# A change to a kernel

A Trainium2 kernel in raw Bass. Each change is traced through the code before it is run; then its result is given, and at the end why.

## The inputs

From the reference program:

~~~python
kernel_name = 'mk_audio_tower_d1_tok_audfeat512_r4_7a560d'
~~~

The reference program's inputs, by name, type and shape:

~~~text
x: float32 [8, 750, 128]
L0_tok_W: float32 [128, 640]
L0_tok_b: float32 [128]
L0_tok_gamma: float32 [128]
L0_tok_beta: float32 [128]
L0_attn_Wq: float32 [128, 128]
L0_attn_bq: float32 [128]
L0_attn_Wk: float32 [128, 128]
L0_attn_bk: float32 [128]
L0_ffn_pos_w: float32 [128, 1, 3]
L0_ffn_pos_b: float32 [128]
L0_ffn_qkv_w: float32 [384, 128]
L0_ffn_qkv_b: float32 [384]
L0_ffn_wo_w: float32 [128, 128]
L0_ffn_wo_b: float32 [128]
~~~

## The kernel

This version passes the check below. Parts that the changes do not touch are left out, as marked.

~~~python
from contextlib import ExitStack
import concourse.bass as bass
from concourse import mybir
P = 128
F32 = mybir.dt.float32
BF16 = mybir.dt.bfloat16
ALU = mybir.AluOpType
ACT = mybir.ActivationFunctionType
AX = mybir.AxisListType
S_AT = (15, 18, 21, 24, 27, 30)
P_AT = tuple(j + 4 for j in S_AT)
A_AT = tuple(j + 5 for j in S_AT)
FRONT = {(8, "G"): "h_rows0", (9, "F"): "h_rows1", (12, "F"): "xn_cols0", (12, "G"): "xn_cols1",
         (13, "F"): "q0", (13, "G"): "q1", (14, "F"): "k0", (14, "G"): "k1"}
for _t in range(6):
    FRONT |= {(S_AT[_t], "F"): f"S0.{_t}", (S_AT[_t], "G"): f"S1.{_t}",
              (P_AT[_t], "F"): f"P0.{_t}", (P_AT[_t], "G"): f"P1.{_t}", (A_AT[_t], "F"): f"A0.{_t}"}
Y_AT = A_AT[-1] + 1
FRONT |= {(Y_AT + 2, "F"): "y_cols0", (Y_AT + 2, "G"): "y_cols1", (Y_AT + 4, "F"): "qh0", (Y_AT + 4, "G"): "qh1",
          (Y_AT + 5, "F"): "kh0", (Y_AT + 5, "G"): "kh1", (Y_AT + 6, "F"): "v0", (Y_AT + 6, "G"): "v1"}
END = {(53, "F"): "o_cols0", (53, "G"): "o_cols1", (54, "F"): "out0", (54, "G"): "out1"}
FRONT_NO = {name: n for n, (_, name) in enumerate(sorted(FRONT.items()))}
END_NO = {name: n for n, (_, name) in enumerate(sorted(END.items()))}
FIRST, LAST_PERIOD = 8, 56
def audio_tower_kernel(nc: bass.Bass, x, tok_W, tok_b, tok_gamma, tok_beta, attn_Wq, attn_bq, attn_Wk, attn_bk,
                       pos_w, pos_b, qkv_w, qkv_b, wo_w, wo_b, out):
    B, T, C = x.shape
    TAPS = tok_W.shape[1] // C
    N = T - TAPS + 1
    H2 = N // 2
    NT = -(-N // P)
    NP = NT * P
    LAST = N - (NT - 1) * P
    XR = T // NT
    HEADS = 8
    D = C // HEADS
    DA = D + 1
    SCALE = float(C) ** -0.5
    EPS = 1e-5
    WEIGHT_LOADS = 16
    TPB = HEADS * NT
    BIG = float(2.0 ** 80)
    assert N == 2 * H2 and XR * NT == T and C == P and H2 <= 512 and NT == 6 and B % 2 == 0
    PAIRS = ((0, 0), (0, 1), (0, 2), (1, 0), (1, 1), (2, 0))
    RQ = len(PAIRS) * D
    NF, NE = len(FRONT), len(END)
    qk_parts = nc.dram_tensor("qk_parts", [B, 2, 3, C, NP], BF16, kind="Internal").ap()
    def front_no(fb, name):
        n = FRONT_NO[name]
        return n if isinstance(fb, int) and fb == 0 else (NF + NE) * fb - NE + n
    def end_no(b, name):
        before = 0 if isinstance(b, int) and b == B - 1 else NF
        return (NF + NE) * (b + 1) - NE + before + END_NO[name]
    with ExitStack() as ctx:
        def sb(name, shape, dt=F32):
            return ctx.enter_context(nc.sbuf_tensor(name, shape, dt))
        def sem(name):
            return ctx.enter_context(nc.semaphore(name))
        pair = [ctx.enter_context(nc.psum_tensor(f"pair{i}", [P, 2, 512], F32)) for i in range(4)]
        ident = sb("ident", [P, P])
        ident_bf = sb("ident_bf", [P, P], BF16)
# ... lines 62 to 92 left out
        h2 = sb("h2", [P, NT, P])
# ... lines 94 to 103 left out
        neg_max = sb("neg_max", [P, 1])
        prob = sb("prob", [P, NP])
        row_sum = sb("row_sum", [P, 1])
        row_inv = sb("row_inv", [P, 1])
        probT = sb("probT", [P, NT, P])
        att = sb("att", [P, P])
        yn = sb("yn", [P, NT, P])
# ... lines 111 to 115 left out
        rem = sb("rem", [P, 2, N])
        parts = sb("parts", [P, 2, 3, NP], BF16)
        v_rows = sb("v_rows", [P, NT, P])
        v_aug = sb("v_aug", [P, NT, HEADS, DA])
        stack = sb("stack", [P, 2, 2, NP], BF16)
        v_head = sb("v_head", [P, 2, NT, DA])
        top_a = sb("top_a", [P, 2, 8])
        top_b = sb("top_b", [P, 2, 8])
        rest = sb("rest", [P, 2, H2])
        shift = sb("shift", [P, 2, RQ + 1], BF16)
        pen = sb("pen", [P, 2, NP], BF16)
        wT = sb("wT", [P, 2, 2, 3 * P])
        o_raw = sb("o_raw", [P, B, NT, HEADS * DA])
# ... lines 129 to 135 left out
        s_mem = sem("memsets_done")
# ... lines 137 to 149 left out
        s_full = sem("job_done")
        s_drain = sem("job_copied_out")
# ... lines 152 to 158 left out
        s_yn = sem("yn_ready")
        s_nmax = sem("attn_max")
        s_prob = sem("attn_probs")
        s_rinv = sem("attn_inverse")
# ... lines 163 to 172 left out
        s_seen = sem("parts_seen")
        s_v = sem("values_ready")
        s_stack = [sem(f"stack{u}_loaded") for u in range(2)]
        s_vh = sem("v_head_ready")
        s_sc = sem("scores_ready")
        s_ta = sem("top_a_found")
        s_rest = sem("rest_ready")
        s_tb = sem("top_b_found")
        s_shift = sem("shift_ready")
        s_ones = sem("row_of_ones")
        s_row = sem("shift_row")
        s_rowc = sem("shift_row_in_stack")
        s_pen = sem("penalty_ready")
        s_st = sem("masked_scoresT")
        s_wT = sem("weightsT_ready")
        s_pv = sem("head_output")
        s_o = sem("o_raw_ready")
# ... lines 190 to 193 left out
        def halves(ap):
            return ap.rearrange("p (h n) -> p h n", h=2)
        def copied(eng, number):
            eng.wait_ge(s_drain, number + 1)
        def periods(eng_period, eng):
            for j in range(FIRST, TPB):
                eng_period(-1, j, front=0)
            for j in range(FIRST):
                eng_period(0, j, front=None)
            with eng.Fori(0, B - 1) as b:
                for j in range(FIRST, LAST_PERIOD):
                    eng_period(b, j, front=b + 1)
            for j in range(FIRST, LAST_PERIOD):
                eng_period(B - 1, j, front=None)
        def begun(b):
            return not (isinstance(b, int) and b < 0)
        def steps(b, j, lag):
            i = j - lag
            if isinstance(b, int) and (b < 0 or (b == 0 and i < 0) or (b == B - 1 and i >= TPB)):
                return None, None
            return i, b * TPB + i
        def job_bank(front, number):
            if isinstance(front, int):
                return pair[number // 2 % 2][:, number % 2, :], 4
            return pair[3][:, 0, :], 1
        def apart(ins):
            return ins.wait_op(s_id0, 2, "sem-ge")
        block = ctx.enter_context(nc.Block())
        @block.sync
# ... lines 223 to 290 left out
        def _(pool):
# ... lines 292 to 299 left out
            nc.gpsimd.affine_select(out=ident_bf[:], in_=ident_bf[:], compare_op=ALU.not_equal, fill=1.0,
                                    base=0, pattern=[[-1, P]], channel_multiplier=1).then_inc(s_id, 1)
            nc.gpsimd.memset(shift[:], 0.0).then_inc(s_mem, 1)
            nc.gpsimd.memset(real[:], 1.0).then_inc(s_mem, 1)
            nc.gpsimd.memset(neg_half[:], -0.5).then_inc(s_mem, 1)
            nc.gpsimd.memset(hb[:, N:NP], 0.0).then_inc(s_mem, 1)
            nc.gpsimd.memset(qT[:, N:NP], 0.0).then_inc(s_mem, 1)
            nc.gpsimd.memset(prob[:, N:NP], 0.0).then_inc(s_mem, 1)
            nc.gpsimd.memset(yT[:, 0:1], 0.0).then_inc(s_mem, 1)
            nc.gpsimd.memset(y2T[:, N:NP], 0.0).then_inc(s_mem, 1)
            nc.gpsimd.memset(parts[:, :, :, N:NP], 0.0).then_inc(s_mem, 1)
            nc.gpsimd.memset(pen[:, :, N:NP], 1.0).then_inc(s_mem, 1)
            nc.gpsimd.memset(v_aug[:, :, :, D:DA], 1.0).then_inc(s_mem, 1)
            pool.wait_ge(s_mem, 11)
            nc.gpsimd.affine_select(out=real[:], in_=real[:], compare_op=ALU.is_ge, fill=0.0, base=N - 1,
                                    pattern=[[-P, NT]], channel_multiplier=-1).then_inc(s_mem, 1)
            pool.wait_ge(s_w, 16 * WEIGHT_LOADS)
            nc.gpsimd.tensor_scalar(bq_s[:], vec[:, 3:4], SCALE, None, ALU.mult).then_inc(s_small, 1)
            nc.gpsimd.tensor_scalar(q2b_s[:], qkvb[:, 0, :], SCALE, None, ALU.mult).then_inc(s_small, 1)
            nc.gpsimd.tensor_scalar(posw1[:], posw[:, 1:2], 1.0, None, ALU.add).then_inc(s_small, 1)
            pool.wait_ge(s_bagg, 2)
            nc.gpsimd.tensor_tensor(tok_rstd[:], tok_ve[:], neg_half[:, 0:1], ALU.pow).then_inc(s_bpow, 1)
            pool.wait_ge(s_mem, 12)
            pool.wait_ge(s_small, 3)
            def front_ops(j, fb):
                for ln, at in ((0, 10), (1, Y_AT)):
                    if j == at:
                        pool.wait_ge(s_lmv, NT * (2 * fb + ln + 1))
                        apart(nc.gpsimd.tensor_scalar(ln_ve[:], ln_mv[:, :, 1], EPS, None, ALU.add)).then_inc(s_lve, 1)
                        pool.wait_ge(s_lve, 2 * fb + ln + 1)
                        nc.gpsimd.tensor_tensor(ln_pow[:], ln_ve[:], neg_half[:], ALU.pow).then_inc(s_lpow, 1)
                        pool.wait_ge(s_lpow, 2 * fb + ln + 1)
                        nc.gpsimd.tensor_tensor(ln_rstd[:], ln_pow[:], real[:], ALU.mult).then_inc(s_lrs, 1)
                if j in A_AT:
                    t = A_AT.index(j)
                    copied(pool, front_no(fb, f"A0.{t}"))
                    nc.gpsimd.tensor_tensor(h2[:, t, :], att[:], h1[:, t, :], ALU.add).then_inc(s_h2, 1)
                if j == Y_AT + 1:
                    pool.wait_ge(s_h2, NT * fb + NT)
                    for t in range(NT):
                        nc.gpsimd.tensor_tensor(hT[:, fb, P * t:P * (t + 1)], h2[:, t, :], wob_row[:], ALU.add
                                                ).then_inc(s_resid, 1)
                for w, name, at in ((0, "qh1", Y_AT + 5), (1, "kh1", Y_AT + 6)):
                    if j == at:
                        copied(pool, front_no(fb, name))
                        nc.gpsimd.tensor_tensor(rem[:, w, :], qf[:, w, :], parts[:, w, 0, 0:N], ALU.subtract
                                                ).then_inc(s_rem, 1)
                    if j == at + 1:
                        pool.wait_ge(s_rem, 2 * fb + w + 1)
                        pool.wait_ge(s_p2, 2 * fb + w + 1)
                        nc.gpsimd.tensor_tensor(parts[:, w, 2, 0:N], rem[:, w, :], parts[:, w, 1, 0:N], ALU.subtract
                                                ).then_inc(s_p3, 1)
                if j in (Y_AT + 8, Y_AT + 9):
                    f = j - Y_AT - 8
                    copied(pool, front_no(fb, "v1"))
                    if f == 0 and not isinstance(fb, int):
                        pool.wait_ge(s_vh, HEADS * fb)
                    for t in range(3 * f, 3 * f + 3):
                        nc.gpsimd.tensor_tensor(v_aug[:, t, :, 0:D], v_rows[:, t, :].rearrange("p (h d) -> p h d", d=D),
                                                vb_row[:].rearrange("p (h d) -> p h d", d=D), ALU.add).then_inc(s_v, 1)
            def period(b, j, front):
                i, n = steps(b, j, 1)
                if i is not None:
                    s = i % 2
                    if i % NT == 0:
                        u = (i // NT) % 2
                        if i % TPB == 0:
                            pool.wait_ge(s_v, NT * (b + i // TPB + 1))
                        if not (isinstance(b, int) and b == 0 and i < 2 * NT):
                            pool.wait_ge(s_pv, n - NT)
                        apart(nc.gpsimd.tensor_copy(v_head[:, u, :, :], v_aug[:, :, (i // NT) % HEADS, :])
                              ).then_inc(s_vh, 1)
                    pool.wait_ge(s_ta, n + 1)
                    if not (isinstance(b, int) and b == 0 and i < 2):
                        pool.wait_ge(s_row, n - 1)
                    apart(nc.gpsimd.tensor_scalar(shift[:, s, RQ:RQ + 1], top_a[:, s, 0:1], -1.0, None, ALU.mult)
                          ).then_inc(s_shift, 1)
                if front is not None:
                    front_ops(j, front)
                if begun(b) and j in (55,):
                    copied(pool, end_no(b, "out1"))
                    pool.wait_ge(s_out, 32 * b + 16)
                    for f in range(2):
                        nc.gpsimd.tensor_tensor(res[:, 3 * f:3 * f + 3, :].rearrange("p t c -> p (t c)"),
                                                proj[:, 3 * f:3 * f + 3, :].rearrange("p t c -> p (t c)"),
                                                hT[:, b, 3 * P * f:3 * P * (f + 1)], ALU.add).then_inc(s_res, 1)
            periods(period, pool)
        @block.tensor
        def _(pe):
            def mm(o, l, r, start=True, stop=True):
                return nc.tensor.matmul(o, lhsT=l, rhs=r, start=start, stop=stop, skip_group_check=True)
# ... lines 391 to 399 left out
            def tok(p, first):
                for u in range(2):
                    pe.wait_ge(s_xin[u], 16 * (p + 1))
                    if not first:
                        pe.wait_ge(s_xT, 2 * p + u - 1)
                    for t in range(NT):
                        last = nc.tensor.transpose(pair[u][:, t // 3, XR * (t % 3):XR * (t % 3 + 1)],
                                                   x_sb[0:XR, u, t, :], ident[0:XR, 0:XR])
                    last.then_inc(s_xps, 1)
                for u in range(2):
                    pe.wait_ge(s_xT, 2 * p + u + 1)
                    if not first:
                        pe.wait_ge(s_h, 2 * p + u - 1)
                    for f in range(2):
                        for c in range(TAPS):
                            last = mm(pair[2 + u][:, f, 0:H2], W_cols[:, c, :], xT[:, u, H2 * f + c:H2 * f + c + H2],
                                      c == 0, c == TAPS - 1)
                    last.then_inc(s_conv, 1)
            tok(0, True)
            with pe.Fori(1, B // 2) as p:
                tok(p, False)
            pe.wait_ge(s_xT, B)
            pe.wait_ge(s_h, B)
            obank = pair[3][:, 1, 0:DA]
            def turn(bank, blocks, src):
                for n, t in enumerate(blocks):
                    last = nc.tensor.transpose(bank[:, P * n:P * (n + 1)], src(t), ident[:])
                return last
            HALF = (range(0, 4), range(4, NT))
            def job(b, j, slot, front):
                if front is not None and (j, slot) in FRONT:
                    name, fb = FRONT[j, slot], front
                    number = front_no(fb, name)
                elif begun(b) and (j, slot) in END:
                    name, fb = END[j, slot], b
                    number = end_no(b, name)
                else:
                    return
                kind = name.split(".")[0][:-1]
                bank, in_turn = job_bank(front, number)
                if in_turn == 1 or name in ("q0", "S0.0") or kind == "A":
                    pe.wait_ge(s_drain, number)
                elif number >= in_turn:
                    pe.wait_ge(s_drain, number - in_turn + 1)
                half = int(name.split(".")[0][-1])
                t = int(name.split(".")[1]) if "." in name else None
                tokens = slice(H2 * half, H2 * (half + 1))
                if kind == "h_rows":
                    pe.wait_ge(s_hb, fb + 1)
                    last = turn(bank, HALF[half], lambda t: hb[:, P * t:P * (t + 1)])
                elif kind == "xn_cols":
                    pe.wait_ge(s_xn, fb + 1)
                    last = turn(bank, HALF[half], lambda t: xn[:, t, :])
                elif kind == "q":
                    last = mm(bank[:, 0:H2], Wq_sb[:], xnT[:, tokens])
                elif kind == "k":
                    last = mm(bank[:, 0:H2], Wk_sb[:], xnT[:, tokens])
                elif kind == "S":
                    last = mm(bank[:, 0:H2], qT[:, P * t:P * (t + 1)], kT[:, tokens])
                elif kind == "P":
                    pe.wait_ge(s_prob, NT * fb + t + 1)
                    last = turn(bank, HALF[half], lambda j: prob[:, P * j:P * (j + 1)])
                elif kind == "A":
                    for k in range(NT):
                        last = mm(bank[:, 0:P], probT[:, k, :], xn[:, k, :], k == 0, k == NT - 1)
                elif kind == "y_cols":
                    pe.wait_ge(s_yn, fb + 1)
                    last = turn(bank, HALF[half], lambda t: yn[:, t, :])
                elif kind in ("qh", "kh"):
                    pe.wait_ge(s_y2, fb + 1)
                    last = mm(bank[:, 0:H2], qkv_cols[:, ("qh", "kh").index(kind), :], y2T[:, tokens])
                elif kind == "v":
                    for n, k in enumerate(HALF[half]):
                        last = mm(bank[:, P * n:P * (n + 1)], y2T[:, P * k:P * (k + 1)], qkv_cols[:, 2, :])
                elif kind == "o_cols":
                    pe.wait_ge(s_on, fb + 1)
                    last = turn(bank, HALF[half], lambda t: o_n[:, t, :, :].rearrange("p h d -> p (h d)"))
                elif kind == "out":
                    for n, k in enumerate(HALF[half]):
                        last = mm(bank[:, P * n:P * (n + 1)], oT[:, P * k:P * (k + 1)], wo_cols[:])
                last.then_inc(s_full, 1)
            def period(b, j, front):
# ... lines 482 to 497 left out
                if i is not None:
                    s, u = i % 2, (i // NT) % 2
                    pe.wait_ge(s_rowc, n + 1)
                    pe.wait_ge(s_pen, n + 1)
                    if not (isinstance(b, int) and b == 0 and i < 1):
                        pe.wait_ge(s_wT, n)
                    for f in range(2):
                        o = pair[2][:, f, :]
                        for k in range(3):
# ... lines 507 to 509 left out
                               True, False)
                            last = mm(dst, pen[:, s, keys], neg_big[:], False, True)
                    last.then_inc(s_st, 1)
                job(b, j, "G", front)
                i, n = steps(b, j, 3)
                if i is not None and not (isinstance(b, int) and b == 0 and i < 1):
                    pe.wait_ge(s_o, n)
                i, n = steps(b, j, 1)
                if i is not None:
                    pe.wait_ge(s_shift, n + 1)
                    if not (isinstance(b, int) and b == 0 and i < 1):
                        pe.wait_ge(s_rowc, n)
                    mm(pair[3][0:RQ + 1, 1, P:2 * P], shift[:, i % 2, :], ident_bf[:]).then_inc(s_row, 1)
                i, n = steps(b, j, 3)
                if i is not None:
                    s, u = i % 2, (i // NT) % 2
                    if i % NT == 0:
                        pe.wait_ge(s_vh, b * HEADS + i // NT + 1)
                    pe.wait_ge(s_wT, n + 1)
                    for k in range(NT):
                        last = mm(obank, wT[:, s, k // 3, P * (k % 3):P * (k % 3 + 1)], v_head[:, u, k, :],
                                  k == 0, k == NT - 1)
                    last.then_inc(s_pv, 1)
            periods(period, pe)
        @block.scalar
        def _(act):
            act.wait_ge(s_wt, 2)
            nc.scalar.activation(W_cols[:, 0:3, :], pair[0][:, 0, 0:3 * P], ACT.Copy).then_inc(s_wc, 1)
            nc.scalar.activation(W_cols[:, 3:TAPS, :], pair[0][:, 1, 0:(TAPS - 3) * P], ACT.Copy).then_inc(s_wc, 1)
            nc.scalar.activation(qkv_cols[:], pair[1][:, 0, 0:3 * P], ACT.Copy).then_inc(s_wc, 1)
            nc.scalar.activation(wo_cols[:], pair[1][:, 1, 0:P], ACT.Copy).then_inc(s_wc, 1)
            def tok(p, first):
                for u in range(2):
                    act.wait_ge(s_xps, 2 * p + u + 1)
                    if not first:
                        act.wait_ge(s_conv, 2 * p + u - 1)
                    nc.scalar.activation(halves(xT[:, u, :]), pair[u][:, :, 0:T // 2], ACT.Copy).then_inc(s_xT, 1)
                for u in range(2):
                    act.wait_ge(s_conv, 2 * p + u + 1)
                    nc.scalar.activation(halves(hT[:, 2 * p + u, 0:N]), pair[2 + u][:, :, 0:H2], ACT.Relu,
                                         bias=vec[:, 0:1]).then_inc(s_h, 1)
            tok(0, True)
            with act.Fori(1, B // 2) as p:
                tok(p, False)
            act.wait_ge(s_bn, 1)
            act.wait_ge(s_small, 3)
            act.wait_ge(s_mem, 12)
            def copy_out(b, j, slot, front):
                if front is not None and (j, slot) in FRONT:
                    name, fb = FRONT[j, slot], front
                    number = front_no(fb, name)
                elif begun(b) and (j, slot) in END:
                    name, fb = END[j, slot], b
                    number = end_no(b, name)
                else:
                    return
                act.wait_ge(s_full, number + 1)
                bank, _ = job_bank(front, number)
                kind = name.split(".")[0][:-1]
                half = int(name.split(".")[0][-1])
                t = int(name.split(".")[1]) if "." in name else None
                tokens = slice(H2 * half, H2 * (half + 1))
                tiles = slice(4 * half, min(4 * half + 4, NT))
                width = P * (4, 2)[half]
                at = 4 * P * half
                wide, product = bank[:, 0:width], bank[:, 0:H2]
                if kind == "h_rows":
                    ins = nc.scalar.activation(h1[:, tiles, :], wide, ACT.Copy)
                elif kind == "xn_cols":
                    ins = nc.scalar.activation(xnT[:, at:at + width], wide, ACT.Copy)
                elif kind == "q":
                    ins = nc.scalar.activation(qT[:, tokens], product, ACT.Identity, bias=bq_s[:], scale=SCALE)
                elif kind == "k":
                    ins = nc.scalar.activation(kT[:, tokens], product, ACT.Identity, bias=vec[:, 4:5])
                elif kind == "S":
                    if half == 0 and not (isinstance(fb, int) and t == 0):
                        act.wait_ge(s_prob, NT * fb + t)
                    ins = nc.scalar.activation(att_sc[:, tokens], product, ACT.Copy)
                elif kind == "P":
                    ins = nc.scalar.activation(probT[:, tiles, :], wide, ACT.Copy)
                elif kind == "A":
                    act.wait_ge(s_rinv, NT * fb + t + 1)
                    if not (isinstance(fb, int) and t == 0):
                        act.wait_ge(s_h2, NT * fb + t)
                    ins = nc.scalar.activation(att[:], bank[:, 0:P], ACT.Copy, scale=row_inv[:])
                elif kind == "y_cols":
                    ins = nc.scalar.activation(yT[:, 1 + at:1 + at + width], wide, ACT.Copy)
                elif kind == "qh":
                    if half == 0 and not isinstance(fb, int):
                        act.wait_ge(s_stored, 96 * fb)
                    nc.scalar.activation(parts[:, 0, 0, tokens], product, ACT.Identity, bias=q2b_s[:], scale=SCALE
                                         ).then_inc(s_p1, 1)
                    ins = nc.scalar.activation(qf[:, 0, tokens], product, ACT.Identity, bias=q2b_s[:], scale=SCALE)
                elif kind == "kh":
                    nc.scalar.activation(parts[:, 1, 0, tokens], product, ACT.Identity, bias=qkvb[:, 1, :]
                                         ).then_inc(s_p1, 1)
                    ins = nc.scalar.activation(qf[:, 1, tokens], product, ACT.Identity, bias=qkvb[:, 1, :])
                elif kind == "v":
                    ins = nc.scalar.activation(v_rows[:, tiles, :], wide, ACT.Copy)
                elif kind == "o_cols":
                    ins = nc.scalar.activation(oT[:, at:at + width], wide, ACT.Copy)
                elif kind == "out":
                    ins = nc.scalar.activation(proj[:, tiles, :], wide, ACT.Copy)
                ins.then_inc(s_drain, 1)
            def period(b, j, front):
                if front is not None and j == FIRST:
                    nc.scalar.activation(hb[:, 0:N], hT[:, front, 0:N], ACT.Identity, bias=bn_bias[:],
                                         scale=bn_scale[:]).then_inc(s_hb, 1)
                i, n = steps(b, j, 4)
                if i is not None:
                    h = (i // NT) % HEADS
                    act.wait_ge(s_pv, n + 1)
                    nc.scalar.activation(o_raw[:, b + i // TPB, i % NT, DA * h:DA * (h + 1)],
                                         pair[3][:, 1, 0:DA], ACT.Copy).then_inc(s_o, 1)
                i, n = steps(b, j, 2)
                if i is not None:
                    act.wait_ge(s_row, n + 1)
                    nc.scalar.activation(stack[RQ:RQ + 1, (i // NT) % 2, 0, P * (i % NT):P * (i % NT + 1)],
                                         pair[3][RQ:RQ + 1, 1, P:2 * P], ACT.Copy).then_inc(s_rowc, 1)
                i, n = steps(b, j, 2)
                if i is not None:
                    s = i % 2
                    act.wait_ge(s_tb, n + 1)
                    if not (isinstance(b, int) and b == 0 and i < 2):
                        act.wait_ge(s_st, n - 1)
                    nc.scalar.activation(halves(pen[:, s, 0:N]), pair[s][:, :, 0:H2], ACT.Relu,
                                         bias=top_b[:, s, 7:8], scale=-1.0).then_inc(s_pen, 1)
                i, n = steps(b, j, 3)
                if i is not None:
                    act.wait_ge(s_st, n + 1)
                    if not (isinstance(b, int) and b == 0 and i < 2):
                        act.wait_ge(s_pv, n - 1)
                    nc.scalar.activation(wT[:, i % 2], pair[2][:, :, 0:3 * P], ACT.Exp).then_inc(s_wT, 1)
                copy_out(b, j, "F", front)
                copy_out(b, j, "G", front)
                if front is not None and j - 2 in S_AT:
                    t = S_AT.index(j - 2)
                    act.wait_ge(s_nmax, NT * front + t + 1)
                    nc.scalar.activation(prob[:, 0:N], att_sc[:], ACT.Exp, bias=neg_max[:],
                                         accum_out=row_sum[:]).then_inc(s_prob, 1)
                if front is not None and j == Y_AT + 2:
                    copied(act, front_no(front, "y_cols1"))
                    nc.scalar.activation(y2a[:], yT[:, 1:N + 1], ACT.Identity, bias=vec[:, 5:6],
                                         scale=posw1[:]).then_inc(s_y2a, 1)
            periods(period, act)
        @block.vector
        def _(dve):
            nc.vector.memset(stack[RQ:RQ + 1, :, 1, :], 1.0).then_inc(s_ones, 1)
            with dve.Fori(0, B // 2) as p:
                for u in range(2):
# ... lines 660 to 665 left out
            dve.wait_ge(s_bagg, 1)
            nc.vector.tensor_scalar(tok_ve[:], tok_mv[:, 1:2], EPS, None, ALU.add).then_inc(s_bagg, 1)
            dve.wait_ge(s_bpow, 1)
            dve.wait_ge(s_w, 16 * WEIGHT_LOADS)
            nc.vector.tensor_tensor(bn_scale[:], tok_rstd[:], vec[:, 1:2], ALU.mult).then_inc(s_bagg, 1)
            dve.wait_ge(s_bagg, 3)
            nc.vector.tensor_tensor(bn_tmp[:], tok_mv[:, 0:1], bn_scale[:], ALU.mult).then_inc(s_bagg, 1)
            dve.wait_ge(s_bagg, 4)
            nc.vector.tensor_tensor(bn_bias[:], vec[:, 2:3], bn_tmp[:], ALU.subtract).then_inc(s_bn, 1)
            dve.wait_ge(s_small, 3)
            def front_ops(j, slot, fb):
                at = j, slot
                for ln, src, dst, stats_at, mv_at, out_at, done in (
                        (0, h1, xn, {(9, "b"): (0, 1, 2), (10, "a"): (3, 4, 5)}, {(10, "b"): range(NT)}, 11, s_xn),
                        (1, h2, yn, {(A_AT[t] + 1, "a"): (t,) for t in range(NT)},
                         {(A_AT[t] + 1, "b"): (t,) for t in range(NT)}, Y_AT + 1, s_yn)):
                    for t in stats_at.get(at, ()):
                        if ln == 0:
                            if t in (0, 3):
                                copied(dve, front_no(fb, f"h_rows{t // 3}"))
                        else:
                            dve.wait_ge(s_h2, NT * fb + t + 1)
                        nc.vector.bn_stats(ln_stats[:, t, :], src[:, t, :]).then_inc(s_lst, 1)
                    for t in mv_at.get(at, ()):
                        dve.wait_ge(s_lst, NT * (2 * fb + ln) + t + 1)
                        apart(nc.vector.bn_aggr(ln_mv[:, t, :], ln_stats[:, t, :])).then_inc(s_lmv, 1)
                    if j == out_at:
                        if slot == "a":
# ... lines 694 to 697 left out
                                                           ln_rstd[:, t:t + 1], ALU.subtract, ALU.mult)
                        if slot == "b":
                            last.then_inc(done, 1)
                if slot == "a" and j - 1 in S_AT:
                    t = S_AT.index(j - 1)
                    copied(dve, front_no(fb, f"S1.{t}"))
                    nc.vector.tensor_reduce(neg_max[:], att_sc[:], AX.X, ALU.max, negate=True).then_inc(s_nmax, 1)
                if slot == "a" and j - 3 in S_AT:
                    t = S_AT.index(j - 3)
                    dve.wait_ge(s_prob, NT * fb + t + 1)
                    nc.vector.reciprocal(row_inv[:], row_sum[:]).then_inc(s_rinv, 1)
                if at == (Y_AT + 3, "a"):
                    dve.wait_ge(s_y2a, fb + 1)
                    nc.vector.scalar_tensor_tensor(y2b[:], yT[:, 0:N], posw[:, 0:1], y2a[:], ALU.mult, ALU.add
                                                   ).then_inc(s_y2b, 1)
                if at == (Y_AT + 3, "b"):
                    dve.wait_ge(s_y2b, fb + 1)
                    nc.vector.scalar_tensor_tensor(y2T[:, 0:N], yT[:, 2:N + 2], posw[:, 2:3], y2b[:],
                                                   ALU.mult, ALU.add).then_inc(s_y2, 1)
                for w, at_w in ((0, (Y_AT + 6, "a")), (1, (Y_AT + 7, "a"))):
                    if at == at_w:
                        dve.wait_ge(s_rem, 2 * fb + w + 1)
                        if w == 0 and not isinstance(fb, int):
                            dve.wait_ge(s_stored, 96 * fb)
                        nc.vector.tensor_copy(parts[:, w, 1, 0:N], rem[:, w, :]).then_inc(s_p2, 1)
            def period(b, j, front):
                i, n = steps(b, j, 1)
                started = not (isinstance(b, int) and b == 0 and i is not None and i < 2)
                if i is not None:
                    s = i % 2
                    scores = pair[s][:, :, 0:H2]
                    dve.wait_ge(s_sc, n + 1)
                    if started:
                        dve.wait_ge(s_shift, n - 1)
                    apart(nc.vector.max(top_a[:, s, :], scores)).then_inc(s_ta, 1)
                if front is not None:
                    front_ops(j, "a", front)
                if begun(b) and j == 52:
                    dve.wait_ge(s_o, (b + 1) * TPB)
                    nc.vector.reciprocal(o_inv[:].rearrange("p t h -> p (t h)"),
                                         o_raw[:, b].rearrange("p t (h d) -> p (t h) d", d=DA)[:, :, D]
                                         ).then_inc(s_oinv, 1)
                if i is not None:
                    dve.wait_ge(s_ta, n + 1)
                    apart(nc.vector.match_replace(rest[:], top_a[:, s, :], scores, -3.0e38)).then_inc(s_rest, 1)
                if front is not None:
                    front_ops(j, "b", front)
                if begun(b) and j == 52:
                    dve.wait_ge(s_oinv, b + 1)
                    nc.vector.tensor_tensor(o_n[:].rearrange("p t h d -> p (t h) d"),
                                            o_raw[:, b].rearrange("p t (h d) -> p (t h) d", d=DA)[:, :, 0:D],
                                            o_inv[:].rearrange("p t h -> p (t h)").unsqueeze(2).broadcast_to(
                                                [P, NT * HEADS, D]), ALU.mult).then_inc(s_on, 1)
                if i is not None:
                    dve.wait_ge(s_rest, n + 1)
                    if started:
                        dve.wait_ge(s_pen, n - 1)
                    apart(nc.vector.max(top_b[:, s, :], rest[:])).then_inc(s_tb, 1)
            periods(period, dve)
_INS = ['x', 'L0_tok_W', 'L0_tok_b', 'L0_tok_gamma', 'L0_tok_beta', 'L0_attn_Wq', 'L0_attn_bq', 'L0_attn_Wk',
        'L0_attn_bk', 'L0_ffn_pos_w', 'L0_ffn_pos_b', 'L0_ffn_qkv_w', 'L0_ffn_qkv_b', 'L0_ffn_wo_w', 'L0_ffn_wo_b']
_OUTS = [((8, 746, 128), 'float32')]
def kernel(**inputs):
# ... lines 761 to 766 left out
    for name in _INS:
        a = _np.ascontiguousarray(inputs[name])
        arrays[f"in_{name}_dram"] = a
        args.append(nc.dram_tensor(f"in_{name}_dram", a.shape, _mybir.dt.from_np(a.dtype), kind="ExternalInput").ap())
    for i, (shape, dtype) in enumerate(_OUTS):
        dt = _mybir.dt.from_np(_np.dtype(dtype))
        args.append(nc.dram_tensor(f"out_{i}_dram", shape, dt, kind="ExternalOutput").ap())
# ... lines 774 to 778 left out
~~~

## The check

Each version is built for the chip and then run in the instruction-level simulator with its race detector on. The run must end, and the outputs must be finite and agree with the reference within bounds. A version can fail by a data race, a semaphore race, a deadlock, NaN or inf, wrong values, a read of memory that it has not written, or a refusal by the build. The simulator fills memory that was never written with NaN and refuses most reads of bytes that still belong to an earlier tile. The race detector takes semaphore waits and drains, with what follows from them, as order. Queue order serves between TensorE's matmuls and transposes, except in the row-tile case below; on another engine it does not order a compute instruction's write after an earlier compute instruction's read, whatever the distance. It also counts as data races, when nothing orders them, two engines on one PSUM bank and 32-partition quadrant, reads included; two matmuls from different row tiles of one tiling mode into one bank and quadrant; and two Pool instructions in which different Q7 cores both read or both write the same 16 partitions, the cores being counted from each operand's start partition. A wait on an engine's compute instruction covers its earlier compute instructions. Most reads of SBUF or PSUM bytes last written under another tensor's name are refused, padding included.

## Change 1, to the kernel above

~~~diff
--- before.py
+++ after.py
@@ -8,17 +8,20 @@
 ACT = mybir.ActivationFunctionType
 AX = mybir.AxisListType
 S_AT = (15, 18, 21, 24, 27, 30)
+MAX_AT = tuple(j + 1 for j in S_AT)
+EXP_AT = tuple(j + 2 for j in S_AT)
 P_AT = tuple(j + 4 for j in S_AT)
 A_AT = tuple(j + 5 for j in S_AT)
-FRONT = {(8, "G"): "h_rows0", (9, "F"): "h_rows1", (12, "F"): "xn_cols0", (12, "G"): "xn_cols1",
-         (13, "F"): "q0", (13, "G"): "q1", (14, "F"): "k0", (14, "G"): "k1"}
+Y_AT = A_AT[-1] + 2
+FRONT = {(8, "F"): "h_rows0", (8, "G"): "h_rows1", (12, "F"): "xn_cols0", (12, "G"): "xn_cols1",
+         (13, "F"): "q0", (13, "G"): "q1", (14, "F"): "k0", (14, "G"): "k1",
+         (Y_AT + 2, "F"): "y_cols0", (Y_AT + 2, "G"): "y_cols1", (Y_AT + 5, "F"): "qh0", (Y_AT + 5, "G"): "qh1",
+         (Y_AT + 6, "F"): "kh0", (Y_AT + 6, "G"): "kh1", (Y_AT + 7, "F"): "v0", (Y_AT + 7, "G"): "v1"}
 for _t in range(6):
     FRONT |= {(S_AT[_t], "F"): f"S0.{_t}", (S_AT[_t], "G"): f"S1.{_t}",
-              (P_AT[_t], "F"): f"P0.{_t}", (P_AT[_t], "G"): f"P1.{_t}", (A_AT[_t], "F"): f"A0.{_t}"}
-Y_AT = A_AT[-1] + 1
-FRONT |= {(Y_AT + 2, "F"): "y_cols0", (Y_AT + 2, "G"): "y_cols1", (Y_AT + 4, "F"): "qh0", (Y_AT + 4, "G"): "qh1",
-          (Y_AT + 5, "F"): "kh0", (Y_AT + 5, "G"): "kh1", (Y_AT + 6, "F"): "v0", (Y_AT + 6, "G"): "v1"}
+              (P_AT[_t], "F"): f"P0.{_t}", (P_AT[_t], "G"): f"P1.{_t}", (A_AT[_t], "G"): f"A0.{_t}"}
 END = {(53, "F"): "o_cols0", (53, "G"): "o_cols1", (54, "F"): "out0", (54, "G"): "out1"}
+SLOT = {name: slot for (_, slot), name in (FRONT | END).items()}
 FRONT_NO = {name: n for n, (_, name) in enumerate(sorted(FRONT.items()))}
 END_NO = {name: n for n, (_, name) in enumerate(sorted(END.items()))}
 FIRST, LAST_PERIOD = 8, 56
@@ -104,7 +107,7 @@
         neg_max = sb("neg_max", [P, 1])
         prob = sb("prob", [P, NP])
         row_sum = sb("row_sum", [P, 1])
-        row_inv = sb("row_inv", [P, 1])
+        row_inv = sb("row_inv", [P, 2])
         probT = sb("probT", [P, NT, P])
         att = sb("att", [P, P])
         yn = sb("yn", [P, NT, P])
@@ -116,9 +119,8 @@
         rem = sb("rem", [P, 2, N])
         parts = sb("parts", [P, 2, 3, NP], BF16)
         v_rows = sb("v_rows", [P, NT, P])
-        v_aug = sb("v_aug", [P, NT, HEADS, DA])
+        v_aug = sb("v_aug", [P, B, NT, HEADS, DA])
         stack = sb("stack", [P, 2, 2, NP], BF16)
-        v_head = sb("v_head", [P, 2, NT, DA])
         top_a = sb("top_a", [P, 2, 8])
         top_b = sb("top_b", [P, 2, 8])
         rest = sb("rest", [P, 2, H2])
@@ -173,7 +175,6 @@
         s_seen = sem("parts_seen")
         s_v = sem("values_ready")
         s_stack = [sem(f"stack{u}_loaded") for u in range(2)]
-        s_vh = sem("v_head_ready")
         s_sc = sem("scores_ready")
         s_ta = sem("top_a_found")
         s_rest = sem("rest_ready")
@@ -212,10 +213,14 @@
             if isinstance(b, int) and (b < 0 or (b == 0 and i < 0) or (b == B - 1 and i >= TPB)):
                 return None, None
             return i, b * TPB + i
-        def job_bank(front, number):
+        def job_bank(front, name):
             if isinstance(front, int):
-                return pair[number // 2 % 2][:, number % 2, :], 4
-            return pair[3][:, 0, :], 1
+                return pair[FRONT_NO[name] // 2 % 2][:, FRONT_NO[name] % 2, :], 4
+            numbers = FRONT_NO if name in FRONT_NO else END_NO
+            back = [numbers[name] - n for other, n in numbers.items() if SLOT[other] == SLOT[name] and n < numbers[name]]
+            return pair[3][:, "FG".index(SLOT[name]), :], min(back, default=1)
+        def values_from(h):
+            return max(0, DA * (h + 1) - P)
         def apart(ins):
             return ins.wait_op(s_id0, 2, "sem-ge")
         block = ctx.enter_context(nc.Block())
@@ -309,7 +314,7 @@
             nc.gpsimd.memset(y2T[:, N:NP], 0.0).then_inc(s_mem, 1)
             nc.gpsimd.memset(parts[:, :, :, N:NP], 0.0).then_inc(s_mem, 1)
             nc.gpsimd.memset(pen[:, :, N:NP], 1.0).then_inc(s_mem, 1)
-            nc.gpsimd.memset(v_aug[:, :, :, D:DA], 1.0).then_inc(s_mem, 1)
+            nc.gpsimd.memset(v_aug[:, :, :, :, D:DA], 1.0).then_inc(s_mem, 1)
             pool.wait_ge(s_mem, 11)
             nc.gpsimd.affine_select(out=real[:], in_=real[:], compare_op=ALU.is_ge, fill=0.0, base=N - 1,
                                     pattern=[[-P, NT]], channel_multiplier=-1).then_inc(s_mem, 1)
@@ -330,8 +335,8 @@
                         nc.gpsimd.tensor_tensor(ln_pow[:], ln_ve[:], neg_half[:], ALU.pow).then_inc(s_lpow, 1)
                         pool.wait_ge(s_lpow, 2 * fb + ln + 1)
                         nc.gpsimd.tensor_tensor(ln_rstd[:], ln_pow[:], real[:], ALU.mult).then_inc(s_lrs, 1)
-                if j in A_AT:
-                    t = A_AT.index(j)
+                if j - 1 in A_AT:
+                    t = A_AT.index(j - 1)
                     copied(pool, front_no(fb, f"A0.{t}"))
                     nc.gpsimd.tensor_tensor(h2[:, t, :], att[:], h1[:, t, :], ALU.add).then_inc(s_h2, 1)
                 if j == Y_AT + 1:
@@ -339,7 +344,7 @@
                     for t in range(NT):
                         nc.gpsimd.tensor_tensor(hT[:, fb, P * t:P * (t + 1)], h2[:, t, :], wob_row[:], ALU.add
                                                 ).then_inc(s_resid, 1)
-                for w, name, at in ((0, "qh1", Y_AT + 5), (1, "kh1", Y_AT + 6)):
+                for w, name, at in ((0, "qh1", Y_AT + 6), (1, "kh1", Y_AT + 7)):
                     if j == at:
                         copied(pool, front_no(fb, name))
                         nc.gpsimd.tensor_tensor(rem[:, w, :], qf[:, w, :], parts[:, w, 0, 0:N], ALU.subtract
@@ -352,23 +357,13 @@
                 if j in (Y_AT + 8, Y_AT + 9):
                     f = j - Y_AT - 8
                     copied(pool, front_no(fb, "v1"))
-                    if f == 0 and not isinstance(fb, int):
-                        pool.wait_ge(s_vh, HEADS * fb)
                     for t in range(3 * f, 3 * f + 3):
-                        nc.gpsimd.tensor_tensor(v_aug[:, t, :, 0:D], v_rows[:, t, :].rearrange("p (h d) -> p h d", d=D),
+                        nc.gpsimd.tensor_tensor(v_aug[:, fb, t, :, 0:D], v_rows[:, t, :].rearrange("p (h d) -> p h d", d=D),
                                                 vb_row[:].rearrange("p (h d) -> p h d", d=D), ALU.add).then_inc(s_v, 1)
             def period(b, j, front):
                 i, n = steps(b, j, 1)
                 if i is not None:
                     s = i % 2
-                    if i % NT == 0:
-                        u = (i // NT) % 2
-                        if i % TPB == 0:
-                            pool.wait_ge(s_v, NT * (b + i // TPB + 1))
-                        if not (isinstance(b, int) and b == 0 and i < 2 * NT):
-                            pool.wait_ge(s_pv, n - NT)
-                        apart(nc.gpsimd.tensor_copy(v_head[:, u, :, :], v_aug[:, :, (i // NT) % HEADS, :])
-                              ).then_inc(s_vh, 1)
                     pool.wait_ge(s_ta, n + 1)
                     if not (isinstance(b, int) and b == 0 and i < 2):
                         pool.wait_ge(s_row, n - 1)
@@ -420,12 +415,12 @@
                 tok(p, False)
             pe.wait_ge(s_xT, B)
             pe.wait_ge(s_h, B)
-            obank = pair[3][:, 1, 0:DA]
+            obank = pair[3][:, 1, 3 * P:4 * P]
             def turn(bank, blocks, src):
                 for n, t in enumerate(blocks):
                     last = nc.tensor.transpose(bank[:, P * n:P * (n + 1)], src(t), ident[:])
                 return last
-            HALF = (range(0, 4), range(4, NT))
+            HALF = (range(0, 3), range(3, NT))
             def job(b, j, slot, front):
                 if front is not None and (j, slot) in FRONT:
                     name, fb = FRONT[j, slot], front
@@ -436,11 +431,14 @@
                 else:
                     return
                 kind = name.split(".")[0][:-1]
-                bank, in_turn = job_bank(front, number)
-                if in_turn == 1 or name in ("q0", "S0.0") or kind == "A":
+                bank, back = job_bank(front, name)
+                i, n = steps(b, j, 4)
+                if slot == "G" and i is not None:
+                    pe.wait_ge(s_o, n + 1)
+                if name in ("q0", "S0.0", "out0") or kind == "A":
                     pe.wait_ge(s_drain, number)
-                elif number >= in_turn:
-                    pe.wait_ge(s_drain, number - in_turn + 1)
+                elif not isinstance(number, int) or number >= back:
+                    pe.wait_ge(s_drain, number - back + 1)
                 half = int(name.split(".")[0][-1])
                 t = int(name.split(".")[1]) if "." in name else None
                 tokens = slice(H2 * half, H2 * (half + 1))
@@ -510,24 +508,24 @@
                                True, False)
                             last = mm(dst, pen[:, s, keys], neg_big[:], False, True)
                     last.then_inc(s_st, 1)
+                i, n = steps(b, j, 1)
+                if i is not None:
+                    pe.wait_ge(s_shift, n + 1)
+                    pe.wait_ge(s_rest, n + 1)
+                    mm(pair[i % 2][0:RQ + 1, 0, 3 * P:4 * P], shift[:, i % 2, :], ident_bf[:]).then_inc(s_row, 1)
                 job(b, j, "G", front)
                 i, n = steps(b, j, 3)
-                if i is not None and not (isinstance(b, int) and b == 0 and i < 1):
-                    pe.wait_ge(s_o, n)
-                i, n = steps(b, j, 1)
-                if i is not None:
-                    pe.wait_ge(s_shift, n + 1)
+                if i is not None:
+                    s, u = i % 2, (i // NT) % 2
+                    if i % TPB == 0:
+                        pe.wait_ge(s_v, NT * (b + i // TPB + 1))
+                    pe.wait_ge(s_wT, n + 1)
                     if not (isinstance(b, int) and b == 0 and i < 1):
-                        pe.wait_ge(s_rowc, n)
-                    mm(pair[3][0:RQ + 1, 1, P:2 * P], shift[:, i % 2, :], ident_bf[:]).then_inc(s_row, 1)
-                i, n = steps(b, j, 3)
-                if i is not None:
-                    s, u = i % 2, (i // NT) % 2
-                    if i % NT == 0:
-                        pe.wait_ge(s_vh, b * HEADS + i // NT + 1)
-                    pe.wait_ge(s_wT, n + 1)
+                        pe.wait_ge(s_o, n)
+                    first = values_from((i // NT) % HEADS)
                     for k in range(NT):
-                        last = mm(obank, wT[:, s, k // 3, P * (k % 3):P * (k % 3 + 1)], v_head[:, u, k, :],
+                        last = mm(obank, wT[:, s, k // 3, P * (k % 3):P * (k % 3 + 1)],
+                                  v_aug[:, b + i // TPB, k, :, :].rearrange("p h d -> p (h d)")[:, first:first + P],
                                   k == 0, k == NT - 1)
                     last.then_inc(s_pv, 1)
             periods(period, pe)
@@ -564,14 +562,14 @@
                 else:
                     return
                 act.wait_ge(s_full, number + 1)
-                bank, _ = job_bank(front, number)
+                bank, _ = job_bank(front, name)
                 kind = name.split(".")[0][:-1]
                 half = int(name.split(".")[0][-1])
                 t = int(name.split(".")[1]) if "." in name else None
                 tokens = slice(H2 * half, H2 * (half + 1))
-                tiles = slice(4 * half, min(4 * half + 4, NT))
-                width = P * (4, 2)[half]
-                at = 4 * P * half
+                tiles = slice(3 * half, 3 * half + 3)
+                width = 3 * P
+                at = width * half
                 wide, product = bank[:, 0:width], bank[:, 0:H2]
                 if kind == "h_rows":
                     ins = nc.scalar.activation(h1[:, tiles, :], wide, ACT.Copy)
@@ -591,7 +589,7 @@
                     act.wait_ge(s_rinv, NT * fb + t + 1)
                     if not (isinstance(fb, int) and t == 0):
                         act.wait_ge(s_h2, NT * fb + t)
-                    ins = nc.scalar.activation(att[:], bank[:, 0:P], ACT.Copy, scale=row_inv[:])
+                    ins = nc.scalar.activation(att[:], bank[:, 0:P], ACT.Copy, scale=row_inv[:, t % 2:t % 2 + 1])
                 elif kind == "y_cols":
                     ins = nc.scalar.activation(yT[:, 1 + at:1 + at + width], wide, ACT.Copy)
                 elif kind == "qh":
@@ -615,17 +613,11 @@
                 if front is not None and j == FIRST:
                     nc.scalar.activation(hb[:, 0:N], hT[:, front, 0:N], ACT.Identity, bias=bn_bias[:],
                                          scale=bn_scale[:]).then_inc(s_hb, 1)
-                i, n = steps(b, j, 4)
-                if i is not None:
-                    h = (i // NT) % HEADS
-                    act.wait_ge(s_pv, n + 1)
-                    nc.scalar.activation(o_raw[:, b + i // TPB, i % NT, DA * h:DA * (h + 1)],
-                                         pair[3][:, 1, 0:DA], ACT.Copy).then_inc(s_o, 1)
                 i, n = steps(b, j, 2)
                 if i is not None:
                     act.wait_ge(s_row, n + 1)
                     nc.scalar.activation(stack[RQ:RQ + 1, (i // NT) % 2, 0, P * (i % NT):P * (i % NT + 1)],
-                                         pair[3][RQ:RQ + 1, 1, P:2 * P], ACT.Copy).then_inc(s_rowc, 1)
+                                         pair[i % 2][RQ:RQ + 1, 0, 3 * P:4 * P], ACT.Copy).then_inc(s_rowc, 1)
                 i, n = steps(b, j, 2)
                 if i is not None:
                     s = i % 2
@@ -634,20 +626,29 @@
                         act.wait_ge(s_st, n - 1)
                     nc.scalar.activation(halves(pen[:, s, 0:N]), pair[s][:, :, 0:H2], ACT.Relu,
                                          bias=top_b[:, s, 7:8], scale=-1.0).then_inc(s_pen, 1)
+                copy_out(b, j - 1, "F", front)
                 i, n = steps(b, j, 3)
                 if i is not None:
                     act.wait_ge(s_st, n + 1)
                     if not (isinstance(b, int) and b == 0 and i < 2):
                         act.wait_ge(s_pv, n - 1)
                     nc.scalar.activation(wT[:, i % 2], pair[2][:, :, 0:3 * P], ACT.Exp).then_inc(s_wT, 1)
-                copy_out(b, j, "F", front)
-                copy_out(b, j, "G", front)
-                if front is not None and j - 2 in S_AT:
-                    t = S_AT.index(j - 2)
+                i, n = steps(b, j, 4)
+                if i is not None:
+                    h = (i // NT) % HEADS
+                    at = 3 * P + DA * h - values_from(h)
+                    act.wait_ge(s_pv, n + 1)
+                    nc.scalar.activation(o_raw[:, b + i // TPB, i % NT, DA * h:DA * (h + 1)],
+                                         pair[3][:, 1, at:at + DA], ACT.Copy).then_inc(s_o, 1)
+                copy_out(b, j - 1, "G", front)
+                if front is not None and j in EXP_AT:
+                    t = EXP_AT.index(j)
                     act.wait_ge(s_nmax, NT * front + t + 1)
+                    if not (isinstance(front, int) and t == 0):
+                        act.wait_ge(s_rinv, NT * front + t)
                     nc.scalar.activation(prob[:, 0:N], att_sc[:], ACT.Exp, bias=neg_max[:],
                                          accum_out=row_sum[:]).then_inc(s_prob, 1)
-                if front is not None and j == Y_AT + 2:
+                if front is not None and j == Y_AT + 3:
                     copied(act, front_no(front, "y_cols1"))
                     nc.scalar.activation(y2a[:], yT[:, 1:N + 1], ACT.Identity, bias=vec[:, 5:6],
                                          scale=posw1[:]).then_inc(s_y2a, 1)
@@ -677,8 +678,8 @@
                 at = j, slot
                 for ln, src, dst, stats_at, mv_at, out_at, done in (
                         (0, h1, xn, {(9, "b"): (0, 1, 2), (10, "a"): (3, 4, 5)}, {(10, "b"): range(NT)}, 11, s_xn),
-                        (1, h2, yn, {(A_AT[t] + 1, "a"): (t,) for t in range(NT)},
-                         {(A_AT[t] + 1, "b"): (t,) for t in range(NT)}, Y_AT + 1, s_yn)):
+                        (1, h2, yn, {(A_AT[t] + 2, "a"): (t,) for t in range(NT)},
+                         {(A_AT[t] + 2, "b"): (t,) for t in range(NT)}, Y_AT + 1, s_yn)):
                     for t in stats_at.get(at, ()):
                         if ln == 0:
                             if t in (0, 3):
@@ -698,23 +699,23 @@
                                                            ln_rstd[:, t:t + 1], ALU.subtract, ALU.mult)
                         if slot == "b":
                             last.then_inc(done, 1)
-                if slot == "a" and j - 1 in S_AT:
-                    t = S_AT.index(j - 1)
+                if slot == "b" and j in MAX_AT:
+                    t = MAX_AT.index(j)
                     copied(dve, front_no(fb, f"S1.{t}"))
                     nc.vector.tensor_reduce(neg_max[:], att_sc[:], AX.X, ALU.max, negate=True).then_inc(s_nmax, 1)
-                if slot == "a" and j - 3 in S_AT:
-                    t = S_AT.index(j - 3)
+                if slot == "a" and j - 1 in EXP_AT:
+                    t = EXP_AT.index(j - 1)
                     dve.wait_ge(s_prob, NT * fb + t + 1)
-                    nc.vector.reciprocal(row_inv[:], row_sum[:]).then_inc(s_rinv, 1)
-                if at == (Y_AT + 3, "a"):
+                    nc.vector.reciprocal(row_inv[:, t % 2:t % 2 + 1], row_sum[:]).then_inc(s_rinv, 1)
+                if at == (Y_AT + 4, "a"):
                     dve.wait_ge(s_y2a, fb + 1)
                     nc.vector.scalar_tensor_tensor(y2b[:], yT[:, 0:N], posw[:, 0:1], y2a[:], ALU.mult, ALU.add
                                                    ).then_inc(s_y2b, 1)
-                if at == (Y_AT + 3, "b"):
+                if at == (Y_AT + 4, "b"):
                     dve.wait_ge(s_y2b, fb + 1)
                     nc.vector.scalar_tensor_tensor(y2T[:, 0:N], yT[:, 2:N + 2], posw[:, 2:3], y2b[:],
                                                    ALU.mult, ALU.add).then_inc(s_y2, 1)
-                for w, at_w in ((0, (Y_AT + 6, "a")), (1, (Y_AT + 7, "a"))):
+                for w, at_w in ((0, (Y_AT + 7, "a")), (1, (Y_AT + 8, "a"))):
                     if at == at_w:
                         dve.wait_ge(s_rem, 2 * fb + w + 1)
                         if w == 0 and not isinstance(fb, int):
~~~

### Trace

1. Hunks in order.
- Schedule: `h_rows0/1` move to (8,F),(8,G); `A0.t` moves to slot G; `Y_AT` becomes 37; `qh`, `kh`, `v` sit at 42, 43, 44; `SLOT` is new.
- `row_inv` becomes [P,2].
- `v_aug` gains a B dimension; `v_head` and `s_vh` go.
- `job_bank`: in-loop F jobs use `pair[3]` bank 0, G jobs bank 1; `back` is the distance to the previous job of that slot.
- Pool: memset widened; `h2` add one period later; `rem` later; `v_head` copy and its waits removed.
- PE: `obank` is `pair[3][:,1,384:512]`; `HALF` is 3+3; new `s_o`/`s_drain` waits; the shift matmul goes to `pair[i%2]` bank 0; PV reads `v_aug`.
- ACT: `copy_out` runs at `j - 1`; `o_raw` copy moved; Exp gains an `s_rinv` wait.
- DVE: max moves to slot "b"; the changed offsets on `A_AT` and `Y_AT` shift by one.

2. SBUF. N=746, NT=6, D=16, DA=17, B=8. `v_aug` grows from 6·136·4=3264 B to 26112 B; `v_head` frees 816 B; net about +22 KiB per partition. Many allocations are left out, so the total cannot be formed.

3. Numbering. Sorted FRONT: h_rows 0,1; xn 2,3; q 4,5; k 6,7; S0.0=8, S1.0=9 (15); S.1=10,11 (18); P.0=12,13 (19); A0.0=14 (20,G); S0.2=15, S1.2=16 (21); P0.1=17, P1.1=18 (22); A0.1=19 (23,G); the pattern repeats. NF=8+30+8=46, NE=4. FRONT ends at j=44, copied at 45; END ends at 54, copied at 55<56. ACT's copy order equals PE's order, so the `s_full` and `s_drain` counts agree.

4. Bank reuse by jobs in the loop. S0.2 (15): previous F job is P0.0 (12), `back`=3, wait `s_drain >= number-2`, which is job 12 copied. P1.1: previous G job is S1.2, `back`=2, correct. First of each slot: `back`=1. For `h_rows1` the wait is `s_drain >= number`, so `h_rows0` must be copied first; ACT copies it at j=9, after `pen` of its step i=7, which needs `s_st >= n-1` and DVE's `top_b`, both issued on earlier PE work. No cycle arises. `o_cols1` behaves alike. `out0` now waits for all copies, so `oT` is whole. Data inputs: `q1` follows `q0`'s full wait; `k0` reads `xnT` under the same wait; `S.t` follows `S0.0`'s wait; `A` waits on everything.

5. Does bank 1 of `pair[3]` collide between G jobs and PV? In PE period j: G job waits `s_o >= n4+1` (copy of step j-4, whose PV ran in period j-1). PV of step j-3 then writes `obank` in the same bank, after `pe.wait_ge(s_wT, n + 1)` and `s_o >= n`. ACT period j order: copy F(j-1), wT(j-3), `o_raw`(j-4), copy G(j-1). PE's G(j) waits `s_o` of step j-4, but the copy G(j-1) comes after that; G(j) waits on it through `s_drain` when G(j-1) exists, being the previous G job. That closes the G job.

6. PV against copy G. ACT reads G(j-1)'s output from bank 1 in ACT period j, after `s_o` for step j-4 is incremented. PE's PV of step j-3 in period j waits `s_wT >= n+1` (ACT period j, before `o_raw`) and `s_o >= n`, with n=b·48+j-3, which means steps up to j-4 copied. Both increments precede copy G(j-1) on ACT. If period j has a G job, its `s_drain` wait covers copy G(j-1). If it has none, an F job at j could cover it, but the j's that follow a G job with no job at all are the question.

7. Periods with a G job: 8, 12-15, then S at 15,18,…,30, P at 19,22,…,34, A at 20,23,…,35, then 39, 42-44, 53, 54. G followed by a period with no job: 8→9, 15→16, 35→36, 39→40, 44→45, 54→55. Take b=0, j=9, inside `Fori`, front=1. PE period 9: no F or G job, so no `s_drain` wait. PV step i=6, n=6, waits `s_wT >= 7` and `s_o >= 6`. ACT period 9: wT of step 6 gives `s_wT`=7; `o_raw` of step 5 gives `s_o`=6; then `copy_out(b, 8, "G")` reads `pair[3][:,1,0:384]` into `h1`. PE at that moment may write `pair[3][:,1,384:512]`, all 128 partitions.

8. Do other printed PE waits in period 9 cover that copy? `s_rowc`, `s_pen >= n+1` and `s_wT >= n` belong to step 7 by their counts: ACT's `rowc` and `pen` at lag 2 in period 9 come before the copy. `s_shift` and `s_rest` for step 8: DVE period 9 issues `match_replace` before `front_ops(9,"b")`, whose wait `copied(h_rows0)` covers only job F. Pool's `shift` for step 8 precedes its front work. The scores block at the top of PE's `period` is left out, so its waits cannot be read; it precedes the ST block, whose `s_st` ACT's wT needs before the copy, so a wait there on the copy would deadlock rather than order. So nothing orders copy G(8) before PV(6).

9. Is the reverse order forced? The copy waits only `s_full >= number+1`, incremented in PE period 8. ACT waits on `s_pv >= 7` only in period 10. The two accesses are unordered. The Trainium skill, "PSUM — Partial Sum Buffer", states that two engines on one bank and quadrant collide even at disjoint columns, and the check counts this as a data race.

10. PV(j-3) against G(j)'s copy in period j+1: `o_raw` of step j-3 waits `s_pv` and precedes that copy on ACT, which orders it. The defect is only PV(j+1-3) at the six gaps.

11. Anything earlier? Prologue (front=0): four banks, `back`=4. `copy_out` at j-1 delays copies; `A0.0` waits `s_drain >= 14`, copied in ACT period 20; its copy in period 21 waits `s_rinv >= 1` from DVE period 18. Exp at 17 follows max at (16,"b"), which follows the copy of S1.0 in ACT 16. P.0 reads `prob`; Exp t=1 at ACT period 20 follows copies of P.0 in that period, which wait `s_full`, so the reads are done. `row_inv` slot t%2 rewritten at t+2: DVE waits `s_prob` of Exp t+2 (period 23 for t=0), after copy A0.0 (21). `att_sc` overwrite waits `s_prob`; `neg_max` overwrite follows the S1 copy, after the previous Exp. Pool `h2` at 21 follows copy A; DVE stats at 22; t=5 at 37, Pool `s_lmv` wait at 37 is met. `y_cols` copied at 40, then `y2a` at 40. No deadlock is found.

12. Shift matmul into `pair[i%2]` bank 0: waits `s_rest >= n+1`, after DVE's last read of scores; ACT's `rowc` and `pen` of that step follow `s_row`. Whether scores i+2 wait for `rowc` is left out; `s_pen` would cover it.

13. PV indices: h=7 gives `first`=8, columns 8:136, `at`=384+119-8=495, ending at 512; h=6 gives `first`=0. `v_aug[b]` is whole after `s_v >= 6(b+1)` and the ones memset.

14. Weighing. The unordered pair in steps 7-9 exists on every schedule and first appears at b=0, j=9. An SBUF refusal would come earlier but cannot be shown. The forecast is a PSUM bank data race between PV and the G copy.

Verdict before the run: it fails with a data race (chance of passing: 6 in 100).

### Result

The version failed with a data race.

~~~text
PsumBankConflict: PSUM bank conflict (core 0): PE WRITE(pair3) and the earlier Activation READ(pair3) both use PSUM bank 7, partitions 0-31, and nothing orders them: the earlier instruction is Activation instruction #110 and engine PE is only synchronized with Activation instructions through #109.
Prior Instruction I-5091 : ACT Activation wait:S[job_done]>=R[Activation_tmp_5088] out=[dt.float32@h1_set+384:[[768, 128], [1, 384]]] in=[dt.float32@pair3_set+512:[[1024, 128], [1, 384]], 0, 1, 0] func=ActivationFunctionType.Copy  update:S[job_copied_out]++1
Current Instruction I-1691 :  PE Matmult wait:S[o_raw_ready]>=R[PE_tmp_1592] out=[dt.float32@pair3_set+896:[[1024, 128], [1, 128]]] in=[dt.float32@v_aug_set:R[PE_tmp_1628][[6528, 128], [1, 128]], dt.float32@wT_set:[[1536, 128], [1, 128]]] start_tensor_calc=True stop_tensor_calc=False tile_size=(128, 128) tile_position=(0, 0) 
~~~

## Trying a fix

Steps 5 to 9 found this fault. Bank 7 is `pair[3][:, 1, :]`: I-5091 is the `h_rows1` copy to `h1`, instruction #110; I-1691 is the first PV matmul into `obank`. Its `s_o` wait reaches only #109. A PV wait for the preceding G copy is missing.

~~~diff
--- before.py
+++ after.py
@@ -523,4 +523,8 @@
                     if not (isinstance(b, int) and b == 0 and i < 1):
                         pe.wait_ge(s_o, n)
+                    if front is not None and (j - 1, "G") in FRONT:
+                        copied(pe, front_no(front, FRONT[j - 1, "G"]))
+                    elif begun(b) and (j - 1, "G") in END:
+                        copied(pe, end_no(b, END[j - 1, "G"]))
                     first = values_from((i // NT) % HEADS)
                     for k in range(NT):
~~~

Every PV block now follows the copy of the preceding period's G job, which closes all six gaps, `out1` included. The main risk is a cycle: ACT's copy in period j needs PE work through period j-1 and earlier DVE and Pool results, so none is visible. Counts use the existing numbering. The left-out head of PE's `period` could still hide a second fault in the scores' bank reuse; that leaves moderate doubt. Chance of passing: 83 in 100.

The patched version passed the check.

The run confirms that the added `copied(pe, ...)` waits order the pair and that the feared cycle does not arise; the version was not run on a chip. The patch cures the fault and gives up the overlap of the PV block with that copy in gap periods. Where period j has a G job, its waits already covered the copy. The forecast's "all six gaps" is false: there are seven, with `A0.4` at 32 and no job at 33.

## Why change 1 failed

The rule that decides the case is the one from the Trainium skill, "PSUM — Partial Sum Buffer": two engines on one bank and quadrant collide even at disjoint columns. Before the change, in-loop jobs used `pair[3][:, 0, :]` while `obank` lay in the other bank, which protected these lines. A chip would be harmed whenever the two accesses overlap: the page reports `PSUM_COLLISION`, status 1004, and wrong data for colliding readers.

The trace in hindsight. Steps 6, 7 and 9 decided it, naming the reported pair.

Steps 7 and 10: "the six gaps" is false; there are seven, since `A0.4` at 32 is followed by jobless period 33.

Step 8: "a wait there on the copy would deadlock" is false on its own count: with period 9's ST block at step 7, ACT's `wT` of step 6 needs `s_st >= 7`, raised in period 8. That lag and the scores block are left-out lines.

The first result settles step 2 (the build accepted the space) and shows that the left-out waits do not order the pair. Step 12 rested on left-out lines; the patched version keeps that matmul and passed, which clears it in the simulator.

To carry over. When a change puts a second user into a PSUM bank or moves an access to it, check for every period, including those with no job, that any two accesses by different engines to one bank and quadrant are ordered, in either direction, by a wait or a chain of waits. Disjoint columns give no protection within one bank and quadrant.
